# A change to a kernel

A Trainium2 kernel in Tile for eight cores. Each change is traced through the code before it is run; then its result is given, and at the end why.

## The inputs

From the reference program:

~~~python
kernel_name = 'mk_prb_d1_jaxref_r4_e408e8'
_drawn_inputs = setup_float32
def setup_float32(seed: int=0):
    np.random.seed(seed)
    _w = jnp.asarray
    def _L0_attn_setup():
        import jax, jax.numpy as jnp
        import numpy as np
        EPS = 0.0001
        key = jax.random.key(0)
        ks = jax.random.split(key, 8)
        B, S, D, N = (4, 1024, 256, 64)
        return {'tokens': jax.random.normal(ks[0], (B, S, D), dtype=jnp.float32), 'norm_w': jnp.ones((D,), dtype=jnp.float32), 'W_in': jax.random.normal(ks[1], (N, D), dtype=jnp.float32) * (1.0 / np.sqrt(D)), 'b_in': jax.random.normal(ks[2], (N,), dtype=jnp.float32) * 0.02, 'W_out': jax.random.normal(ks[3], (D, N), dtype=jnp.float32) * (1.0 / np.sqrt(N)), 'b_out': jax.random.normal(ks[4], (D,), dtype=jnp.float32) * 0.02, 'W_skip': jax.random.normal(ks[5], (D, D), dtype=jnp.float32) * (1.0 / np.sqrt(D)), 'b_skip': jax.random.normal(ks[6], (D,), dtype=jnp.float32) * 0.02, 'log_decay': jnp.zeros((N,), dtype=jnp.float32)}
    _L0_attn_in = _L0_attn_setup()
    def _L0_ffn_setup():
        import jax, jax.numpy as jnp
        import numpy as np
        B, S, H, I, E = (2, 1024, 256, 128, 8)
        key = jax.random.key(0)
        ks = jax.random.split(key, 5)
        scale_h = 1.0 / np.sqrt(H)
        scale_i = 1.0 / np.sqrt(I)
        return {'hidden_states': jax.random.normal(ks[0], (B, S, H), dtype=jnp.float32), 'gate_w': jax.random.normal(ks[1], (E, H), dtype=jnp.float32) * scale_h, 'w_gate': jax.random.normal(ks[2], (E, I, H), dtype=jnp.float32) * scale_h, 'w_up': jax.random.normal(ks[3], (E, I, H), dtype=jnp.float32) * scale_h, 'w_down': jax.random.normal(ks[4], (E, H, I), dtype=jnp.float32) * scale_i}
    _L0_ffn_in = _L0_ffn_setup()
    _d = {'L0_attn_tokens': _L0_attn_in['tokens'], 'L0_attn_norm_w': _L0_attn_in['norm_w'], 'L0_attn_W_in': _L0_attn_in['W_in'], 'L0_attn_b_in': _L0_attn_in['b_in'], 'L0_attn_W_out': _L0_attn_in['W_out'], 'L0_attn_b_out': _L0_attn_in['b_out'], 'L0_attn_W_skip': _L0_attn_in['W_skip'], 'L0_attn_b_skip': _L0_attn_in['b_skip'], 'L0_attn_log_decay': _L0_attn_in['log_decay'], 'L0_ffn_gate_w': _L0_ffn_in['gate_w'], 'L0_ffn_w_gate': _L0_ffn_in['w_gate'], 'L0_ffn_w_up': _L0_ffn_in['w_up'], 'L0_ffn_w_down': _L0_ffn_in['w_down']}
    _x0 = _d['L0_attn_tokens']
    _d['L0_attn_tokens'] = jax.random.normal(jax.random.fold_in(jax.random.key(0), 1), (2, 2048, 256), dtype=_x0.dtype)
    del _x0
    return _d
def setup_float32(seed=0):
    import zlib
    import numpy as np
    out = dict(_drawn_inputs(seed))
    spreads = {'L0_attn_norm_w': (1.0, 0.2), 'L0_attn_log_decay': (0.0, 0.485)}
    factors = {'L0_attn_b_in': 3.839, 'L0_attn_b_out': 7.522, 'L0_attn_b_skip': 7.031}
    for name, (base, spread) in spreads.items():
        noise = np.random.default_rng([zlib.crc32(name.encode()), seed]).standard_normal(out[name].shape)
        drawn = base * np.exp(spread * noise) if base else spread * noise
        out[name] = jnp.asarray(drawn.astype(out[name].dtype))
    for name, factor in factors.items():
        out[name] = (out[name] * factor).astype(out[name].dtype)
    return out
def setup_inputs():
    return {k: jnp.asarray(v).astype(jnp.bfloat16) for k, v in setup_float32(0).items()}
~~~

## The kernel

This version passes the check below.

~~~python
from concourse import bass, mybir
from concourse.replica_groups import get_cc_xor_peer_info
ET = mybir.EngineType
AF = mybir.ActivationFunctionType
ALU = mybir.AluOpType
AX = mybir.AxisListType
BF = mybir.dt.bfloat16
F32 = mybir.dt.float32
EIGHT = ("core_a", "core_b", "hbm")
E1, E2 = 1e-5, 1e-4
def input_shard_spec():
    return {
        "L0_attn_tokens": ("core_a", ("core_b", "hbm"), None),
        "L0_ffn_w_gate": (EIGHT, None, None),
        "L0_ffn_w_up": (EIGHT, None, None),
        "L0_ffn_w_down": (EIGHT, None, None),
    }
def kernel(tc, ins, outs):
    nc = tc.nc
    with (
        tc.sbuf_pool(name="sb", bufs=1) as sb,
        tc.sbuf_pool(name="wk", bufs=4) as wk,
        tc.psum_pool(name="pa", bufs=3) as pa,
        tc.psum_pool(name="pg", bufs=5) as pg,
        tc.manual_schedule(),
    ):
        body(tc, ins, outs, sb, wk, pa, pg)
def body(tc, ins, outs, sb, wk, pa, pg):
    nc = tc.nc
    V, A, P, T = nc.vector, nc.scalar, nc.gpsimd, nc.tensor
    out = outs[0]
    x = ins["L0_attn_tokens"]
    of = out[:, :, :].rearrange("b s d -> (b s) d").rearrange("(r p i) d -> i p r d", r=8, i=4)
    def tl(shape, dt, name):
        return sb.tile(shape, dt, name=name)
    def ps(shape, dt, name):
        return pg.tile(shape, dt, name=name, tag="g")
    Wg = tl([128, 8, 256], BF, "Wg")
    Wu = tl([128, 8, 256], BF, "Wu")
    Wd = tl([128, 8, 256], BF, "Wd")
    FA = tl([8, 64], BF, "FA")
    every = [tl([128, 8, 256], BF, "every%d" % i) for i in range(4)]
    mo = [tl([128, 256], BF, "mo%d" % i) for i in range(4)]
    with tc.collective(
        replica_groups=[list(range(8))],
        shared_outs=[Wg[:], Wu[:], Wd[:], FA[:]] + [e[:] for e in every],
        sems=9,
    ) as cc:
        xt = tl([128, 4, 256], BF, "xt")
        xr = x[:, :, :].rearrange("b (p i) d -> p (b i) d", i=4)
        wgn = tl([128, 256], BF, "wgn")
        wun = tl([128, 256], BF, "wun")
        wdn = tl([128, 2, 128], BF, "wdn")
        gwn = tl([8, 256], BF, "gwn")
        wsn = tl([128, 2, 256], BF, "wsn")
        win = tl([64, 256], BF, "win")
        wo2 = tl([128, 2, 128], BF, "wo2")
        nw = tl([128, 2], BF, "nw")
        bin_ = tl([128, 1], BF, "bin_")
        ld = tl([128, 1], BF, "ld")
        ldr = ins["L0_attn_log_decay"][:].rearrange("(p o) -> p o", o=1)
        row = lambda n: ins[n][:].rearrange("(o p) -> o p", o=1)
        bbc = tl([128, 2, 256], BF, "bbc")
        for dst, src in (
            (xt[:, 0:2], xr[:, 0:2]),
            (xt[:, 2:4], xr[:, 2:4]),
            (wgn[:], ins["L0_ffn_w_gate"][0]),
            (gwn[:], ins["L0_ffn_gate_w"][:, :]),
            (wun[:], ins["L0_ffn_w_up"][0]),
            (wdn[:], ins["L0_ffn_w_down"][0].rearrange("(p j) i -> p j i", j=2)),
            (nw[:], ins["L0_attn_norm_w"][:].rearrange("(c p) -> p c", c=2)),
            (win[:], ins["L0_attn_W_in"][:, :]),
            (wsn[:], ins["L0_attn_W_skip"][:, :].rearrange("(c p) d -> p c d", p=128)),
            (wo2[:, :, 0:64], ins["L0_attn_W_out"][:, :].rearrange("(c p) n -> p c n", p=128)),
        ):
            nc.sync.dma_start(out=dst, in_=src)
        ones = tl([128, 512], BF, "ones")
        V.memset(ones[:], 1.0)
        one1 = tl([128, 1], F32, "one1")
        V.memset(one1[:], 1.0)
        scr = tl([128, 1], F32, "scr")
        A.activation(scr[:], one1[:], AF.Sqrt)
        ini = tl([128, 1], F32, "ini")
        V.memset(ini[0:64, :], 1.0)
        V.memset(ini[64:128, :], 0.0)
        eps = tl([128, 2], F32, "eps")
        V.memset(eps[:, 0:1], E1)
        V.memset(eps[:, 1:2], E1 * E2)
        csel = tl([64, 9], F32, "csel")
        V.memset(csel[:], 0.0)
        d0 = tl([64, 2, 4], F32, "d0")
        V.memset(d0[:], 0.0)
        wiT = tl([128, 2, 128], BF, "wiT")
        V.memset(wiT[:], 0.0)
        V.memset(bin_[0:64, :], 0.0)
        pid = V.partition_id()
        iot = tl([128, 128], F32, "iot")
        P.iota(iot[:], pattern=[[1, 128]], base=0, channel_multiplier=-1, allow_small_or_imprecise_dtypes=True)
        ident = tl([128, 128], BF, "ident")
        V.tensor_scalar(ident[:], iot[:], 0.0, None, ALU.is_equal)
        for dst, src in (
            (bin_[64:128, :], ins["L0_attn_b_in"][:].rearrange("(p o) -> p o", o=1)),
            (ld[0:64, :], ldr),
            (ld[64:128, :], ldr),
        ):
            P.dma_start(out=dst, in_=src)
        desc = tl([128, 8], F32, "desc")
        P.iota(desc[:], pattern=[[-1, 8]], base=8, channel_multiplier=0, allow_small_or_imprecise_dtypes=True)
        warm = pa.tile([128, 512], F32, name="warm", tag="a")
        for _ in range(4):
            T.matmul(warm[:], ones[:, :128], ones[:], start=True, stop=True)
        xT = tl([128, 2, 512], BF, "xT")
        mg = tl([128, 256], BF, "mg")
        mu = tl([128, 256], BF, "mu")
        md = tl([128, 256], BF, "md")
        def idle(n):
            for _ in range(n):
                T.matmul(warm[:, 0:128], ones[:, :128], ones[:, :128], start=True, stop=True)
        def trans(dst, src, i):
            for c in range(2):
                T.transpose(dst[:, c], src[:, i, c * 128 : c * 128 + 128], ident[:])
        def bcast(k, dst, src, pat="R p f -> S p R f"):
            inc = cc.remote_dma_broadcast_einops(dst[:], src[:], remote_sem=cc.sems[k], repeat=pat)
            cc.wait_inc(cc.sems[k], inc, acquire=[dst[:]])
        def cols(i, n=1):
            return slice(i * 128, (i + n) * 128)
        for i in range(2):
            xp = ps([128, 2, 128], BF, "xp%d" % i)
            trans(xp, xt, i)
            A.copy(xT[:, :, cols(i)], xp[:])
        wpg = ps([128, 256], BF, "wpg")
        for c in range(2):
            T.transpose(wpg[:, cols(c)], wgn[:, cols(c)], ident[:])
        A.copy(mg[:], wpg[:])
        bcast(0, Wg, mg)
        xp = ps([128, 2, 2, 128], BF, "xp2")
        for i in range(2):
            trans(xp[:, :, i], xt, 2 + i)
        A.copy(xT[:, :, cols(2)], xp[:, :, 0])
        gps = ps([128, 2, 8], BF, "gps")
        for c in range(2):
            T.transpose(gps[:, c], gwn[:, cols(c)], ident[:8, :8])
        wpu = ps([128, 256], BF, "wpu")
        for c in range(2):
            T.transpose(wpu[:, cols(c)], wun[:, cols(c)], ident[:])
        wpd = pa.tile([128, 256], BF, name="wpd", tag="a")
        for j in range(2):
            T.transpose(wpd[:, cols(j)], wdn[:, j], ident[:])
        st = tl([128, 4, 6], F32, "st")
        mv = tl([128, 4, 2], F32, "mv")
        gwT = tl([128, 2, 8], BF, "gwT")
        for i in range(4):
            V.bn_stats(st[:, i], xt[:, i])
        for i in range(4):
            V.bn_aggr(mv[:, i], st[:, i])
        V.tensor_copy(gwT[:], gps[:])
        sq = tl([128, 2, 4], F32, "sq")
        rs = tl([128, 2, 4], F32, "rs")
        A.activation(sq[:, 1], mv[:, :, 1], AF.Sqrt, scale=1.0 + E2, bias=eps[:, 1:2])
        A.activation(sq[:, 0], mv[:, :, 1], AF.Sqrt, bias=eps[:, 0:1])
        A.copy(xT[:, :, cols(3)], xp[:, :, 1])
        A.activation(scr[:], one1[:], AF.Silu)
        V.tensor_copy(mu[:], wpu[:])
        bcast(1, Wu, mu)
        G1 = ps([128, 8], F32, "G1")
        L = ps([128, 4, 8], F32, "L")
        for c in range(2):
            T.matmul(G1[:], ones[:, :128], gwT[:, c], start=(c == 0), stop=(c == 1))
        for i in range(4):
            for c in range(2):
                T.matmul(L[:, i], xT[:, c, cols(i)], gwT[:, c], start=(c == 0), stop=(c == 1))
        idle(4)
        ips = ps([128, 2, 64], BF, "ips")
        for c in range(2):
            T.transpose(ips[:, c], win[:, cols(c)], ident[:64, :64])
        V.reciprocal(rs[:, 1], sq[:, 1])
        lt = tl([128, 4, 8], F32, "lt")
        V.tensor_tensor(
            lt[:],
            mv[:, :, 0].unsqueeze(2).to_broadcast([128, 4, 8]),
            G1[:].unsqueeze(1).to_broadcast([128, 4, 8]),
            ALU.mult,
        )
        x2 = tl([128, 4, 256], BF, "x2")
        x2T = tl([128, 2, 512], BF, "x2T")
        def mkx2(i):
            V.tensor_scalar(x2[:, i], xt[:, i], mv[:, i, 0:1], rs[:, 1, i : i + 1], ALU.subtract, ALU.mult)
        nms = tl([128, 4], F32, "nms")
        V.scalar_tensor_tensor(nms[:], mv[:, :, 0], -1.0, rs[:, 1], ALU.mult, ALU.mult)
        P.tensor_scalar(x2[:, 3], xt[:, 3], rs[:, 1, 3:4], nms[:, 3:4], ALU.mult, ALU.add)
        mkx2(0)
        V.reciprocal(rs[:, 0], sq[:, 0])
        V.tensor_tensor(lt[:], L[:], lt[:], ALU.subtract)
        mkx2(1)
        mx = tl([128, 4], F32, "mx")
        V.tensor_reduce(mx[:], lt[:], AX.X, ALU.max)
        mkx2(2)
        tv = tl([128, 4], F32, "tv")
        V.tensor_tensor(tv[:], mx[:], rs[:, 0], ALU.mult)
        eq = tl([128, 4, 8], F32, "eq")
        V.tensor_tensor(eq[:], lt[:], mx[:].unsqueeze(2).to_broadcast([128, 4, 8]), ALU.is_equal)
        th = tl([128, 4], F32, "th")
        A.activation(th[:], tv[:], AF.Tanh, scale=0.5)
        x2p = [ps([128, 2, 128], BF, "x2p%d" % i) for i in range(2)]
        x2q = ps([128, 2, 2, 128], BF, "x2q")
        P.tensor_copy(wo2[:, :, 64:128], wo2[:, :, 0:64])
        nwf = tl([128, 2], F32, "nwf")
        P.tensor_copy(nwf[:], nw[:])
        swp = pa.tile([128, 3, 256], BF, name="swp", tag="a")
        trans(x2p[0], x2, 0)
        trans(x2p[1], x2, 1)
        V.tensor_copy(x2T[:, :, cols(0)], x2p[0][:])
        rq = tl([128, 4], F32, "rq")
        V.scalar_tensor_tensor(rq[:], rs[:, 0], 0.5, sq[:, 1], ALU.mult, ALU.mult)
        V.tensor_copy(x2T[:, :, cols(1)], x2p[1][:])
        G = tl([128, 2, 4], BF, "G")
        V.scalar_tensor_tensor(G[:, 0], th[:], 1.0, rq[:], ALU.add, ALU.mult)
        V.tensor_tensor(eq[:], eq[:], desc[:].unsqueeze(1).to_broadcast([128, 4, 8]), ALU.mult)
        V.tensor_tensor(wiT[:, :, 64:128], ips[:], nw[:].unsqueeze(2).to_broadcast([128, 2, 64]), ALU.mult)
        V.tensor_reduce(G[:, 1], eq[:], AX.X, ALU.max)
        for i in range(2):
            trans(x2q[:, :, i], x2, 2 + i)
        A.copy(x2T[:, :, 256:512].rearrange("p c (i t) -> p c i t", i=2), x2q[:])
        A.copy(md[:].rearrange("p (h j) -> p j h", j=2), wpd[:].rearrange("p (j h) -> p j h", j=2))
        bcast(2, Wd, md)
        P.dma_start(out=bbc[:, 0], in_=row("L0_attn_b_out").to_broadcast([128, 256]))
        P.dma_start(out=bbc[:, 1], in_=row("L0_attn_b_skip").to_broadcast([128, 256]))
        rps = pa.tile([128, 512], F32, name="rps", tag="a")
        cps = ps([128, 512], F32, "cps")
        for i in range(4):
            T.matmul(rps[:, cols(i)], G[:, 0, i : i + 1].to_broadcast([128, 128]), ident[:], start=True, stop=True)
        for i in range(4):
            T.matmul(cps[:, cols(i)], G[:, 1, i : i + 1].to_broadcast([128, 128]), ident[:], start=True, stop=True)
        for c in range(2):
            for k in range(2):
                T.transpose(swp[:, c, cols(k)], wsn[:, k, cols(c)], ident[:])
        for c in range(2):
            T.transpose(swp[:, 2, cols(c)], wo2[:, c], ident[:])
        cb = tl([128, 512], BF, "cb")
        dec = tl([128, 1], F32, "dec")
        A.copy(cb[:], cps[:])
        A.activation(dec[:], ld[:], AF.Tanh, scale=0.5)
        xsT = tl([128, 2, 512], BF, "xsT")
        mask = tl([128, 8, 512], BF, "mask")
        def mkxs(i):
            s = cols(i)
            V.tensor_tensor(xsT[:, :, s], x2T[:, :, s], rps[:, s].unsqueeze(1).to_broadcast([128, 2, 128]), ALU.mult)
        def mkmask(e):
            V.tensor_scalar(mask[:, e], cb[:], float(8 - e), None, ALU.is_equal)
        mkxs(0)
        mkxs(1)
        V.tensor_scalar(dec[:], dec[:], 0.5, 0.5, ALU.mult, ALU.add)
        for e in range(4):
            mkmask(e)
        ups = ps([128, 512], F32, "ups")
        for c in range(2):
            T.matmul(ups[:], wiT[:, c], x2T[:, c], start=(c == 0), stop=(c == 1))
        uT = tl([128, 512], BF, "uT")
        A.activation(
            uT[:].rearrange("n (p i) -> n i p", i=4), ups[:].rearrange("n (i p) -> n i p", i=4), AF.Identity, bias=bin_[:]
        )
        rb = tl([128, 256], BF, "rb")
        A.copy(rb[:], rps[:, 256:512])
        S = tl([128, 512], BF, "S")
        V.tensor_tensor_scan(S[:], dec[:].to_broadcast([128, 512]), uT[:], ini[:], ALU.mult, ALU.add)
        Sr = S[:].rearrange("n (p i) -> n i p", i=4)
        for i in range(2, 4):
            P.tensor_tensor(
                xsT[:, :, cols(i)], x2T[:, :, cols(i)],
                rb[:, cols(i - 2)].unsqueeze(1).to_broadcast([128, 2, 128]), ALU.mult,
            )
        xres = tl([128, 4, 256], F32, "xres")
        bsum = tl([128, 256], F32, "bsum")
        nmr = tl([128, 4], F32, "nmr")
        r1 = tl([128, 4], F32, "r1")
        P.tensor_tensor(nmr[:], mv[:, :, 0], rs[:, 0], ALU.mult)
        P.tensor_scalar(r1[:], rs[:, 0], 1.0, None, ALU.add)
        P.tensor_scalar(nmr[:], nmr[:], -1.0, None, ALU.mult)
        accs = {}
        wsT = tl([128, 2, 256], BF, "wsT")
        def acc(t):
            return accs[t][:]
        def skip(t):
            for c in range(2):
                T.matmul(acc(t), x2T[:, c, cols(t)], wsT[:, c], start=False, stop=False)
        steps = [(t, q, 4) for t in range(4) for q in (0, 4)][:7] + [(3, 4, 2), (3, 6, 2)]
        gu, hs, sgs, us = {}, {}, {}, {}
        def up(k, part):
            t, q, n = steps[k]
            ts = slice(t * 128, t * 128 + 128)
            p_ = ps([128, n, 128], F32, part)
            W = Wg if part == "g" else Wu
            for j in range(n):
                for c in range(2):
                    T.matmul(p_[:, j], W[:, q + j, c * 128 : c * 128 + 128], xsT[:, c, ts], start=(c == 0), stop=(c == 1))
            if part == "u" and k == 8:
                us[k] = p_
                return
            r_ = wk.tile([128, n, 128], BF, name="s" + part)
            if part == "g":
                A.activation(r_[:], p_[:], AF.Silu)
                sgs[k] = r_
            else:
                A.copy(r_[:], p_[:])
                us[k] = r_
        def hmul(k):
            t, q, n = steps[k]
            ts = slice(t * 128, t * 128 + 128)
            sm = wk.tile([128, n, 128], BF, name="sm")
            V.tensor_tensor(sm[:], sgs[k][:], mask[:, q : q + n, ts], ALU.mult)
            h = wk.tile([128, n, 128], BF, name="h")
            V.tensor_tensor(h[:], us[k][:], sm[:], ALU.mult)
            hs[k] = h
        def down(k, stop=False):
            t, q, n = steps[k]
            if q == 0:
                accs[t] = pa.tile([128, 256], F32, name="acc%d" % t, tag="a")
            for j in range(n):
                T.matmul(acc(t), hs[k][:, j], Wd[:, q + j], start=(q == 0 and j == 0), stop=(stop and j == n - 1))
        woS = tl([128, 256], BF, "woS")
        def states(t, stop):
            T.matmul(acc(t), Sr[:, t], woS[:], start=False, stop=stop)
        def res(t, d=slice(0, 256)):
            V.tensor_tensor(mo[t][:, d], accs[t][:, d], xres[:, t, d], ALU.add)
        def mkres(i):
            P.tensor_scalar(xres[:, i], xt[:, i], r1[:, i : i + 1], nmr[:, i : i + 1], ALU.mult, ALU.add)
            if i == 0:
                P.tensor_tensor(bsum[:], bbc[:, 0], bbc[:, 1], ALU.add)
            P.tensor_tensor(xres[:, i], xres[:, i], bsum[:], ALU.add)
        up(0, "g")
        up(0, "u")
        up(1, "g")
        up(1, "u")
        up(2, "g")
        fps = ps([1, 64], BF, "fps")
        T.transpose(fps[:], S[64:128, 511:512], ident[64:128, 64:128])
        up(2, "u")
        for c in range(2):
            A.activation(wsT[:, c], swp[:, c], AF.Copy, scale=nwf[:, c : c + 1])
        frow = tl([1, 64], BF, "frow")
        hmul(0)
        V.tensor_copy(frow[:], fps[:])
        bcast(3, FA, frow, "R p f -> S (R p) f")
        for i in range(4):
            mkres(i)
        for e in range(4, 8):
            mkmask(e)
        hmul(1)
        down(0)
        up(3, "g")
        up(3, "u")
        A.copy(woS[64:128, :], swp[64:128, 2])
        woT = tl([64, 256], BF, "woT")
        A.copy(woT[:], swp[0:64, 2])
        hmul(2)
        V.tensor_copy(d0[:, :, 1:4], S[0:64, 511:512].unsqueeze(2).to_broadcast([64, 2, 3]))
        down(1)
        up(4, "g")
        ftp = ps([64, 8], BF, "ftp")
        T.transpose(ftp[:], FA[:], ident[:8, :8])
        up(4, "u")
        fT = tl([64, 8], F32, "fT")
        V.tensor_copy(fT[:], ftp[:])
        V.tensor_tensor_scan(csel[:, 1:9], d0[:].rearrange("p a b -> p (a b)"), fT[:], 0.0, ALU.mult, ALU.add)
        V.memset(csel[:, 4:5], 0.0)
        car = tl([64, 1], F32, "car")
        V.tensor_copy(car[:], csel[:, bass.ds(pid, 1)])
        V.tensor_scalar(woS[0:64, :], woT[:], car[:], None, ALU.mult)
        hmul(3)
        down(2)
        skip(0)
        skip(1)
        states(0, True)
        up(5, "g")
        up(5, "u")
        res(0)
        hmul(4)
        down(3)
        states(1, True)
        up(6, "g")
        up(6, "u")
        res(1)
        hmul(5)
        down(4)
        skip(2)
        down(5)
        states(2, True)
        hmul(6)
        res(2)
        for k in (7, 8):
            up(k, "g")
            up(k, "u")
        down(6)
        skip(3)
        states(3, False)
        hmul(7)
        down(7)
        hmul(8)
        down(8, True)
        res(3)
        for arm in tc.SwitchCoreId([ET.Pool, ET.SP], n=128):
            r = arm.logical % 8
            if r:
                pi = get_cc_xor_peer_info(arm.logical, r)
                for i in range(4):
                    cc.remote_dma(
                        every[i][:, r], mo[i][:], remote_sem=cc.sems[4 + i + (i == 3 and r >= 4)],
                        pid=pi.peer_pid, routing_id=pi.peer_routing_id, dma_engine_mask=pi.peer_dma_mask,
                    )
            else:
                w = [bin(get_cc_xor_peer_info(arm.logical + q, q).peer_dma_mask).count("1") for q in range(1, 8)]
                cc.wait_entry_barrier(synchronizes=[e[:] for e in every])
                for i in range(3):
                    cc.wait_inc(cc.sems[4 + i], sum(w), acquire=[every[i][:]])
                cc.wait_inc(cc.sems[7], sum(w[:3]), acquire=[every[3][:, 1:4]])
                cc.wait_inc(cc.sems[8], sum(w[3:]), acquire=[every[3][:, 4:8]])
                for i in range(3):
                    nc.sync.dma_start(out=of[i][:, 0], in_=mo[i][:])
                    nc.sync.dma_start(out=of[i][:, 1:], in_=every[i][:, 1:])
                nc.sync.dma_start(out=of[3][:, 0], in_=mo[3][:])
                nc.sync.dma_start(out=of[3][:, 1:4], in_=every[3][:, 1:4])
                nc.sync.dma_start(out=of[3][:, 4:8], in_=every[3][:, 4:8])
~~~

## The check

Each version is built for the chip and then run in the instruction-level simulator with its race detector on. The run must end, and the outputs must be finite and agree with the reference within bounds. A version can fail by a data race, a semaphore race, a deadlock, NaN or inf, wrong values, a read of memory that it has not written, or a refusal by the build. The simulator fills memory that was never written with NaN and refuses most reads of bytes that still belong to an earlier tile. Tile gives a tile its slot at its first write; tiles of one tag take their slots in the order in which the code first writes them, while other ready work may be reordered; a deadlock over slots is found when the kernel is built.

## Change 1, to the kernel above

~~~diff
--- before.py
+++ after.py
@@ -40,7 +40,7 @@
     Wd = tl([128, 8, 256], BF, "Wd")
     FA = tl([8, 64], BF, "FA")
     every = [tl([128, 8, 256], BF, "every%d" % i) for i in range(4)]
-    mo = [tl([128, 256], BF, "mo%d" % i) for i in range(4)]
+    mo = [e[:, 0] for e in every]
     with tc.collective(
         replica_groups=[list(range(8))],
         shared_outs=[Wg[:], Wu[:], Wd[:], FA[:]] + [e[:] for e in every],
@@ -68,9 +68,9 @@
             (gwn[:], ins["L0_ffn_gate_w"][:, :]),
             (wun[:], ins["L0_ffn_w_up"][0]),
             (wdn[:], ins["L0_ffn_w_down"][0].rearrange("(p j) i -> p j i", j=2)),
+            (wsn[:], ins["L0_attn_W_skip"][:, :].rearrange("(c p) d -> p c d", p=128)),
             (nw[:], ins["L0_attn_norm_w"][:].rearrange("(c p) -> p c", c=2)),
             (win[:], ins["L0_attn_W_in"][:, :]),
-            (wsn[:], ins["L0_attn_W_skip"][:, :].rearrange("(c p) d -> p c d", p=128)),
             (wo2[:, :, 0:64], ins["L0_attn_W_out"][:, :].rearrange("(c p) n -> p c n", p=128)),
         ):
             nc.sync.dma_start(out=dst, in_=src)
@@ -154,11 +154,11 @@
         for i in range(4):
             V.bn_aggr(mv[:, i], st[:, i])
         V.tensor_copy(gwT[:], gps[:])
+        V.tensor_copy(xT[:, :, cols(3)], xp[:, :, 1])
         sq = tl([128, 2, 4], F32, "sq")
         rs = tl([128, 2, 4], F32, "rs")
         A.activation(sq[:, 1], mv[:, :, 1], AF.Sqrt, scale=1.0 + E2, bias=eps[:, 1:2])
         A.activation(sq[:, 0], mv[:, :, 1], AF.Sqrt, bias=eps[:, 0:1])
-        A.copy(xT[:, :, cols(3)], xp[:, :, 1])
         A.activation(scr[:], one1[:], AF.Silu)
         V.tensor_copy(mu[:], wpu[:])
         bcast(1, Wu, mu)
@@ -169,10 +169,11 @@
         for i in range(4):
             for c in range(2):
                 T.matmul(L[:, i], xT[:, c, cols(i)], gwT[:, c], start=(c == 0), stop=(c == 1))
-        idle(4)
+        swp = pa.tile([128, 3, 256], BF, name="swp", tag="a")
+        for c in range(2):
+            for k in range(2):
+                T.transpose(swp[:, c, cols(k)], wsn[:, k, cols(c)], ident[:])
         ips = ps([128, 2, 64], BF, "ips")
-        for c in range(2):
-            T.transpose(ips[:, c], win[:, cols(c)], ident[:64, :64])
         V.reciprocal(rs[:, 1], sq[:, 1])
         lt = tl([128, 4, 8], F32, "lt")
         V.tensor_tensor(
@@ -189,14 +190,16 @@
         V.scalar_tensor_tensor(nms[:], mv[:, :, 0], -1.0, rs[:, 1], ALU.mult, ALU.mult)
         P.tensor_scalar(x2[:, 3], xt[:, 3], rs[:, 1, 3:4], nms[:, 3:4], ALU.mult, ALU.add)
         mkx2(0)
+        V.tensor_tensor(lt[:], L[:], lt[:], ALU.subtract)
         V.reciprocal(rs[:, 0], sq[:, 0])
-        V.tensor_tensor(lt[:], L[:], lt[:], ALU.subtract)
-        mkx2(1)
         mx = tl([128, 4], F32, "mx")
         V.tensor_reduce(mx[:], lt[:], AX.X, ALU.max)
-        mkx2(2)
+        mkx2(1)
         tv = tl([128, 4], F32, "tv")
         V.tensor_tensor(tv[:], mx[:], rs[:, 0], ALU.mult)
+        rq = tl([128, 4], F32, "rq")
+        V.scalar_tensor_tensor(rq[:], rs[:, 0], 0.5, sq[:, 1], ALU.mult, ALU.mult)
+        mkx2(2)
         eq = tl([128, 4, 8], F32, "eq")
         V.tensor_tensor(eq[:], lt[:], mx[:].unsqueeze(2).to_broadcast([128, 4, 8]), ALU.is_equal)
         th = tl([128, 4], F32, "th")
@@ -206,18 +209,17 @@
         P.tensor_copy(wo2[:, :, 64:128], wo2[:, :, 0:64])
         nwf = tl([128, 2], F32, "nwf")
         P.tensor_copy(nwf[:], nw[:])
-        swp = pa.tile([128, 3, 256], BF, name="swp", tag="a")
         trans(x2p[0], x2, 0)
         trans(x2p[1], x2, 1)
         V.tensor_copy(x2T[:, :, cols(0)], x2p[0][:])
-        rq = tl([128, 4], F32, "rq")
-        V.scalar_tensor_tensor(rq[:], rs[:, 0], 0.5, sq[:, 1], ALU.mult, ALU.mult)
-        V.tensor_copy(x2T[:, :, cols(1)], x2p[1][:])
+        V.tensor_tensor(eq[:], eq[:], desc[:].unsqueeze(1).to_broadcast([128, 4, 8]), ALU.mult)
         G = tl([128, 2, 4], BF, "G")
         V.scalar_tensor_tensor(G[:, 0], th[:], 1.0, rq[:], ALU.add, ALU.mult)
-        V.tensor_tensor(eq[:], eq[:], desc[:].unsqueeze(1).to_broadcast([128, 4, 8]), ALU.mult)
+        V.tensor_copy(x2T[:, :, cols(1)], x2p[1][:])
+        V.tensor_reduce(G[:, 1], eq[:], AX.X, ALU.max)
         V.tensor_tensor(wiT[:, :, 64:128], ips[:], nw[:].unsqueeze(2).to_broadcast([128, 2, 64]), ALU.mult)
-        V.tensor_reduce(G[:, 1], eq[:], AX.X, ALU.max)
+        for c in range(2):
+            T.transpose(ips[:, c], win[:, cols(c)], ident[:64, :64])
         for i in range(2):
             trans(x2q[:, :, i], x2, 2 + i)
         A.copy(x2T[:, :, 256:512].rearrange("p c (i t) -> p c i t", i=2), x2q[:])
@@ -226,14 +228,13 @@
         P.dma_start(out=bbc[:, 0], in_=row("L0_attn_b_out").to_broadcast([128, 256]))
         P.dma_start(out=bbc[:, 1], in_=row("L0_attn_b_skip").to_broadcast([128, 256]))
         rps = pa.tile([128, 512], F32, name="rps", tag="a")
+        rp0 = ps([128, 128], F32, "rp0")
         cps = ps([128, 512], F32, "cps")
-        for i in range(4):
+        T.matmul(rp0[:], G[:, 0, 0:1].to_broadcast([128, 128]), ident[:], start=True, stop=True)
+        for i in range(1, 4):
             T.matmul(rps[:, cols(i)], G[:, 0, i : i + 1].to_broadcast([128, 128]), ident[:], start=True, stop=True)
         for i in range(4):
             T.matmul(cps[:, cols(i)], G[:, 1, i : i + 1].to_broadcast([128, 128]), ident[:], start=True, stop=True)
-        for c in range(2):
-            for k in range(2):
-                T.transpose(swp[:, c, cols(k)], wsn[:, k, cols(c)], ident[:])
         for c in range(2):
             T.transpose(swp[:, 2, cols(c)], wo2[:, c], ident[:])
         cb = tl([128, 512], BF, "cb")
@@ -244,7 +245,7 @@
         mask = tl([128, 8, 512], BF, "mask")
         def mkxs(i):
             s = cols(i)
-            V.tensor_tensor(xsT[:, :, s], x2T[:, :, s], rps[:, s].unsqueeze(1).to_broadcast([128, 2, 128]), ALU.mult)
+            V.tensor_tensor(xsT[:, :, s], x2T[:, :, s], (rps[:, s] if i else rp0[:]).unsqueeze(1).to_broadcast([128, 2, 128]), ALU.mult)
         def mkmask(e):
             V.tensor_scalar(mask[:, e], cb[:], float(8 - e), None, ALU.is_equal)
         mkxs(0)
@@ -283,7 +284,7 @@
         def skip(t):
             for c in range(2):
                 T.matmul(acc(t), x2T[:, c, cols(t)], wsT[:, c], start=False, stop=False)
-        steps = [(t, q, 4) for t in range(4) for q in (0, 4)][:7] + [(3, 4, 2), (3, 6, 2)]
+        steps = [(0, 0, 4), (1, 0, 4), (0, 4, 4), (1, 4, 4), (2, 0, 4), (2, 4, 4), (3, 0, 4), (3, 4, 2), (3, 6, 2)]
         gu, hs, sgs, us = {}, {}, {}, {}
         def up(k, part):
             t, q, n = steps[k]
@@ -321,20 +322,17 @@
         def states(t, stop):
             T.matmul(acc(t), Sr[:, t], woS[:], start=False, stop=stop)
         def res(t, d=slice(0, 256)):
-            V.tensor_tensor(mo[t][:, d], accs[t][:, d], xres[:, t, d], ALU.add)
+            V.tensor_tensor(every[t][:, 0, d], accs[t][:, d], xres[:, t, d], ALU.add)
         def mkres(i):
             P.tensor_scalar(xres[:, i], xt[:, i], r1[:, i : i + 1], nmr[:, i : i + 1], ALU.mult, ALU.add)
             if i == 0:
                 P.tensor_tensor(bsum[:], bbc[:, 0], bbc[:, 1], ALU.add)
             P.tensor_tensor(xres[:, i], xres[:, i], bsum[:], ALU.add)
-        up(0, "g")
-        up(0, "u")
-        up(1, "g")
-        up(1, "u")
-        up(2, "g")
+        for k in range(3):
+            up(k, "g")
+            up(k, "u")
         fps = ps([1, 64], BF, "fps")
         T.transpose(fps[:], S[64:128, 511:512], ident[64:128, 64:128])
-        up(2, "u")
         for c in range(2):
             A.activation(wsT[:, c], swp[:, c], AF.Copy, scale=nwf[:, c : c + 1])
         frow = tl([1, 64], BF, "frow")
@@ -343,9 +341,9 @@
         bcast(3, FA, frow, "R p f -> S (R p) f")
         for i in range(4):
             mkres(i)
+        hmul(1)
         for e in range(4, 8):
             mkmask(e)
-        hmul(1)
         down(0)
         up(3, "g")
         up(3, "u")
@@ -359,6 +357,7 @@
         ftp = ps([64, 8], BF, "ftp")
         T.transpose(ftp[:], FA[:], ident[:8, :8])
         up(4, "u")
+        hmul(3)
         fT = tl([64, 8], F32, "fT")
         V.tensor_copy(fT[:], ftp[:])
         V.tensor_tensor_scan(csel[:, 1:9], d0[:].rearrange("p a b -> p (a b)"), fT[:], 0.0, ALU.mult, ALU.add)
@@ -366,7 +365,6 @@
         car = tl([64, 1], F32, "car")
         V.tensor_copy(car[:], csel[:, bass.ds(pid, 1)])
         V.tensor_scalar(woS[0:64, :], woT[:], car[:], None, ALU.mult)
-        hmul(3)
         down(2)
         skip(0)
         skip(1)
@@ -396,7 +394,9 @@
         hmul(7)
         down(7)
         hmul(8)
-        down(8, True)
+        for d in (slice(0, 128), slice(128, 256)):
+            for j in range(2):
+                T.matmul(accs[3][:, d], hs[8][:, j], Wd[:, 6 + j, d], start=False, stop=(j == 1 and d.start == 128))
         res(3)
         for arm in tc.SwitchCoreId([ET.Pool, ET.SP], n=128):
             r = arm.logical % 8
@@ -404,7 +404,7 @@
                 pi = get_cc_xor_peer_info(arm.logical, r)
                 for i in range(4):
                     cc.remote_dma(
-                        every[i][:, r], mo[i][:], remote_sem=cc.sems[4 + i + (i == 3 and r >= 4)],
+                        every[i][:, r], mo[i], remote_sem=cc.sems[4 + i + (i == 3 and r >= 4)],
                         pid=pi.peer_pid, routing_id=pi.peer_routing_id, dma_engine_mask=pi.peer_dma_mask,
                     )
             else:
@@ -415,8 +415,6 @@
                 cc.wait_inc(cc.sems[7], sum(w[:3]), acquire=[every[3][:, 1:4]])
                 cc.wait_inc(cc.sems[8], sum(w[3:]), acquire=[every[3][:, 4:8]])
                 for i in range(3):
-                    nc.sync.dma_start(out=of[i][:, 0], in_=mo[i][:])
-                    nc.sync.dma_start(out=of[i][:, 1:], in_=every[i][:, 1:])
-                nc.sync.dma_start(out=of[3][:, 0], in_=mo[3][:])
-                nc.sync.dma_start(out=of[3][:, 1:4], in_=every[3][:, 1:4])
+                    nc.sync.dma_start(out=of[i], in_=every[i][:])
+                nc.sync.dma_start(out=of[3][:, 0:4], in_=every[3][:, 0:4])
                 nc.sync.dma_start(out=of[3][:, 4:8], in_=every[3][:, 4:8])
~~~

### Trace

1. The hunks, in order.
 - `mo` becomes `e[:, 0]`, a view of each `every[i]`.
 - The `wsn` load moves ahead of `nw` and `win` on the sync queue.
 - The copy into `xT[:, :, cols(3)]` goes from ScalarE to VectorE, ahead of both Sqrts.
 - `idle(4)` goes. `swp` (tag "a") and its `wsn` transposes come in there. The two `win` transposes into `ips` leave that place.
 - VectorE statistics are reordered: `lt`, `mx`, `mkx2(1)`, `rq`.
 - The old `swp` line goes. `eq`, `G` and the second `x2T` copy are reordered. The `ips` transposes now follow the `wiT` multiply.
 - `rp0` (tag "g") takes column block 0 of `rps`, and `mkxs(0)` reads it.
 - `steps` is permuted, `res` writes `every[t][:, 0, d]`, and the `up` and `fps` order changes.
 - `hmul(1)` precedes the late masks, and `hmul(3)` precedes the `fT` chain.
 - `down(8, True)` is opened into two column halves.
 - The remote source is `mo[i]`, and the output DMAs are merged.

2. `mo` as a view. Each `every[i]` is [128, 8, 256], so `e[:, 0]` is [128, 256], the old `mo` shape. Does any peer write row 0? Peers write `every[i][:, r]` only with r = 1..7, since r = 0 takes the `else` arm. Row 0 is therefore written only by `res`, which is traced before the switch. The merged `of[i]` is [128, 8, 256], matching `every[i][:]`. Rows 1 to 7 are acquired by `cc.wait_inc(cc.sems[4 + i], ...)`, and for i = 3 the two waits on sems 7 and 8 cover 1:4 and 4:8. Increments and waits are unchanged in number.

3. `wsn` load order: same destination and source, and its readers are the `swp` transposes, which come after it in the code. That closes on the tracked dependence.

4. `xT` copy: VectorE reads `xp[:, :, 1]` (bf16 in PSUM, a legal read) and writes SBUF. ScalarE also reads that bank for `cols(2)`. Could the two collide? Tile serializes same-bank accesses by two engines within a tensor. The write precedes the `L` matmuls that read `cols(3)`.

5. Tag "a", three slots. First writes: `warm` takes slot 0, `wpd` slot 1, `swp` slot 2, `rps` can take the slot of `warm`, `acc0` can take that of `wpd`, then `acc1`, `acc2`, `acc3`. With `idle(4)` gone, `warm` has no access after the opening matmuls, and `idle` has no other call. `swp` is 3 × 256 × 2 = 1536 bytes, inside one bank. `acc1` can take the slot of `rps`, last read by `mkxs(1)` and the `rb` copy. `acc2` (first written in `down(4)`) can take that of `swp`, last read by the `wsT`, `woS` and `woT` copies, all earlier. `acc3` needs `acc0`, whose last read `res(0)` precedes `down(6)`. No cycle appears.

6. `ips`. The removed lines stood before `V.reciprocal(rs[:, 1], sq[:, 1])`:
 `T.transpose(ips[:, c], win[:, cols(c)], ident[:64, :64])` for c = 0, 1. The tile call `ips = ps([128, 2, 64], BF, "ips")` stays there but writes nothing. Who writes `ips` before its reader? The reader is
 `V.tensor_tensor(wiT[:, :, 64:128], ips[:], nw[:]..., ALU.mult)`.
 Going down the new code between the tile call and this line, the TensorE instructions are the `trans(x2p[0], ...)` and `trans(x2p[1], ...)` calls, which write `x2p`. No line names `ips`. The two transposes into `ips` come directly after the multiply.

7. Is this only a textual order that the framework would repair? Dependences come from the access history as the code is traced. At the multiply, `ips` has no earlier writer, so there is no read-after-write edge. The later transposes get a write-after-read edge: they must run after the multiply. So the order read-then-write is enforced, and no schedule can put the transposes first. The multiply reads all 128 × 2 × 64 elements of a tile that has no first write, and so no slot of its own at that point. Its content is unwritten PSUM or bytes that belong to an earlier tag "g" tile. The transposed `W_in` that arrives afterwards is read by nobody, because `wiT[:, :, 64:128]` is not computed again.

8. If such a read were let through, `wiT` would feed `ups`, `uT`, the scan `S`, then `fps` and `states`, so NaN or wrong values would follow. Those are downstream of the read in step 6.

9. VectorE statistics: `lt[:] = L - lt` still precedes `mx`. `tv` reads `mx` and `rs[:, 0]`, both written above it. `rq` reads `rs[:, 0]` and `sq[:, 1]`, both written. `eq` is multiplied by `desc` after the `is_equal` and before the reduce into `G[:, 1]`. `G[:, 0]` uses `th` and `rq`. All in order.

10. `rp0`: one matmul writes 128 × 128 fp32, 512 bytes. `rps[:, 0:128]` is now unwritten; its readers are `mkxs(1)` (128:256) and `rb` (256:512), so nobody touches it. `mkxs(0)` reads `rp0[:]`, and `i` = 0 selects that branch.

11. `steps`: indices 0..8 are (0,0), (1,0), (0,4), (1,4), (2,0), (2,4), (3,0), (3,4,2), (3,6,2). `down(0)` starts `acc0`, `down(1)` starts `acc1`, `down(2)` finishes the experts of token block 0 before `states(0, True)`, and `down(3)` those of block 1 before `states(1, True)`. `skip(1)` comes after `down(1)`, so its start=False adds. `hmul(1)` uses masks 0 to 3 (q = 0), made earlier; `hmul(2)` and `hmul(3)` use 4 to 7, made before them.

12. `down(8)` by halves: four matmuls, all start=False, onto `acc3` whose bits `down(6)` set. The products are `hs[8][:, j]` by `Wd[:, 6 + j, d]`, the same sum. Only the last has stop=True. The sum is complete when `res(3)` reads it.

13. Ranking. The one fault found is the read of `ips` ahead of its only writers, certain on every schedule because the dependence itself fixes that order. The other changes close. The forecast is a refused read of memory that was never written or that holds another tile's data. A NaN, or a refusal during the build for a tile without a slot, is the less likely form of the same fault.

Verdict before the run: it reads memory that it has not written, or goes out of bounds (chance of passing: 3 in 100).

### Result

The version read memory that it had not written, or went out of bounds.

~~~text
concourse.bass_interp.WorkerFailure: Worker process crashed during simulation: 1 (exit code 1), 2 (exit code 1), 3 (exit code 1), 4 (exit code 1), 5 (exit code 1), 6 (exit code 1), 7 (exit code 1), 8 (exit code 1)
Worker 1 raised RuntimeError: Attempt to read data for psum tensor ips_247 (id: 12) accessed memory that's potentially conflicting with
- wpu_203 (line 37, id: 7)
(The other workers' errors are in this exception's `raised`, and on stderr.)
~~~

## Trying a fix

Steps 6 and 7 found it: the `wiT` multiply reads `ips_247` (id 12) before both transposes write it. The conflicting `wpu_203` (id 7) is an earlier tag "g" tile, and line 37 is the return in `ps`. Both writers must precede the multiply.

~~~diff
--- before.py
+++ after.py
@@ -218,7 +218,7 @@
         V.tensor_copy(x2T[:, :, cols(1)], x2p[1][:])
         V.tensor_reduce(G[:, 1], eq[:], AX.X, ALU.max)
+        for c in range(2):
+            T.transpose(ips[:, c], win[:, cols(c)], ident[:64, :64])
         V.tensor_tensor(wiT[:, :, 64:128], ips[:], nw[:].unsqueeze(2).to_broadcast([128, 2, 64]), ALU.mult)
-        for c in range(2):
-            T.transpose(ips[:, c], win[:, cols(c)], ident[:64, :64])
         for i in range(2):
             trans(x2q[:, :, i], x2, 2 + i)
~~~

The transposes now give `ips` its slot and fill all 128 elements per partition before the multiply. Its first write falls between those of `x2p1` and `x2q`; five tag "g" slots suffice, since `xp2`, `gps`, `wpu`, `G1` and `L` are released by reads already traced, so no cycle arises. The remaining risk is a fault hidden until now, chiefly the row 0 view of `every` or the column halves of `down(8)`, and both look sound. Chance of passing: 90 in 100.

The patched version passed the check.

The run confirms that both transposes ahead of the `wiT` multiply cure the fault, and that the other hunks pass together; none was tested alone, and nothing was run on a chip. The patch adds only the true write-before-read order and gives up only the late place of the transposes. They could also stand right after `ips = ps([128, 2, 64], BF, "ips")`, as before the change, which would order the write and the read in the same way; that place was not run with the other hunks.

## Why change 1 failed

Tile records dependences in the order of the code, so a read written ahead of its only writer stays ahead of it; the check's description adds that a tile has no slot before its first write. Before the change, the transposes after `idle(4)` protected the multiply. A chip would be harmed too: the program fixes the order, so `wiT` columns 64 to 127 would not hold the transposed `W_in`.

The trace in hindsight. Steps 6 and 7 decided it. Step 7 left open "unwritten PSUM or bytes that belong to an earlier tag "g" tile"; the message settles the second. Step 13's less likely forms, NaN or a build refusal, did not occur.

Step 5 is too narrow in "`acc3` needs `acc0`": by its own chain `acc0`, `acc1` and `acc2` hold the three slots of tag "a", and each is read by its `res` before `down(6)`, so any of them can give way. The patched version passed with this order of tiles, the view `mo` and the halves of `down(8)` in place, so no second fault showed.

To carry over. When a change moves a producer or its consumer in traced code, find for each tile the first write and the first read in the new text: a read traced ahead of its only writer is kept in that wrong order by the dependence tracking.
